# A change to a kernel

A Trainium2 kernel in Tile for eight cores. Each change is traced through the code before it is run; then its result is given, and at the end why.

## The inputs

From the reference program:

~~~python
kernel_name = 'mk_adaln_d1_jaxref_r8_479349'
_drawn_inputs = setup_float32
def setup_float32(seed: int=0):
    np.random.seed(seed)
    _w = jnp.asarray
    def _L0_attn_setup():
        import jax, jax.numpy as jnp
        import numpy as np
        B, S, H = (4, 256, 256)
        key = jax.random.key(0)
        k1, k2, k3 = jax.random.split(key, 3)
        xav_qkv = float(np.sqrt(6.0 / (H + 3 * H)))
        xav_out = float(np.sqrt(6.0 / (H + H)))
        return {'hidden_states': jax.random.normal(k1, (B, S, H), dtype=jnp.float32), 'w_qkv': jax.random.uniform(k2, (3 * H, H), minval=-xav_qkv, maxval=xav_qkv, dtype=jnp.float32), 'b_qkv': jnp.zeros((3 * H,), dtype=jnp.float32), 'w_out': jax.random.uniform(k3, (H, H), minval=-xav_out, maxval=xav_out, dtype=jnp.float32), 'b_out': jnp.zeros((H,), dtype=jnp.float32)}
    _L0_attn_in = _L0_attn_setup()
    def _L0_ffn_setup():
        import jax, jax.numpy as jnp
        import numpy as np
        GROUP_SIZE = 64
        def ternary_quant(w_fp32, g=GROUP_SIZE):
            w = w_fp32.astype(jnp.bfloat16)
            w_g = w.reshape(-1, g)
            scale = jnp.clip(jnp.mean(jnp.abs(w_g), axis=-1, keepdims=True), 1e-08, None)
            q = jnp.clip(jnp.round(w_g / scale), -1, 1)
            w_hat = (q * scale).reshape(w.shape)
            return w + jax.lax.stop_gradient(w_hat - w)
        def rms_norm(x):
            eps = jnp.finfo(x.dtype).eps.astype(jnp.float32)
            xf = x.astype(jnp.float32)
            inv = jax.lax.rsqrt(jnp.mean(xf * xf, axis=-1, keepdims=True) + eps)
            return (xf * inv).astype(x.dtype)
        key = jax.random.key(0)
        k1, k2, k3 = jax.random.split(key, 3)
        B, S, D = (2, 256, 256)
        H = 4 * D
        x = jax.random.normal(k1, (B, S, D), dtype=jnp.float32).astype(jnp.bfloat16)
        w_gate_up = jax.random.normal(k2, (2 * H, D), dtype=jnp.float32) * 0.02
        w_proj = jax.random.normal(k3, (D, H), dtype=jnp.float32) * 0.02
        return {'x': x, 'w_gate_up': w_gate_up, 'w_proj': w_proj}
    _L0_ffn_in = _L0_ffn_setup()
    _L0_c = _w((lambda *s: np.random.randn(*s).astype(np.float32) * 0.05)(2, 256))
    _L0_wmod = _w((lambda *s: np.random.randn(*s).astype(np.float32) * 0.05)(256, 6 * 256) * 256 ** (-0.5))
    _d = {'L0_attn_hidden_states': _L0_attn_in['hidden_states'], 'L0_attn_w_qkv': _L0_attn_in['w_qkv'], 'L0_attn_b_qkv': _L0_attn_in['b_qkv'], 'L0_attn_w_out': _L0_attn_in['w_out'], 'L0_attn_b_out': _L0_attn_in['b_out'], 'L0_ffn_w_gate_up': _L0_ffn_in['w_gate_up'], 'L0_ffn_w_proj': _L0_ffn_in['w_proj'], 'L0_c': _L0_c, 'L0_wmod': _L0_wmod}
    _x0 = _d['L0_attn_hidden_states']
    _d['L0_attn_hidden_states'] = jax.random.normal(jax.random.fold_in(jax.random.key(0), 1), (2, 512, 256), dtype=_x0.dtype)
    del _x0
    return _d
def setup_float32(seed=0):
    import zlib
    import numpy as np
    out = dict(_drawn_inputs(seed))
    spreads = {'L0_attn_b_qkv': (0.0, 0.333), 'L0_attn_b_out': (0.0, 0.338)}
    factors = {}
    for name, (base, spread) in spreads.items():
        noise = np.random.default_rng([zlib.crc32(name.encode()), seed]).standard_normal(out[name].shape)
        drawn = base * np.exp(spread * noise) if base else spread * noise
        out[name] = jnp.asarray(drawn.astype(out[name].dtype))
    for name, factor in factors.items():
        out[name] = (out[name] * factor).astype(out[name].dtype)
    return out
def setup_inputs():
    return {k: jnp.asarray(v).astype(jnp.bfloat16) for k, v in setup_float32(0).items()}
~~~

## The kernel

This version passes the check below.

~~~python
from contextlib import ExitStack
import concourse.bass as bass
from concourse import mybir
from concourse.libnrt import PhysicalAddress, get_dma_mask_from_physical, logical_to_physical_core_id
from concourse.masks import make_identity
BF = mybir.dt.bfloat16
F32 = mybir.dt.float32
I16 = mybir.dt.int16
ALU = mybir.AluOpType
AF = mybir.ActivationFunctionType
X = mybir.AxisListType.X
E = mybir.EngineType
def input_shard_spec():
    return {
        "L0_attn_hidden_states": ("core_a", None, None),
        "L0_c": ("core_a", None),
        "L0_ffn_w_gate_up": (("core_a", "core_b", "hbm"), None),
        "L0_ffn_w_proj": (None, ("core_a", "core_b", "hbm")),
    }
def kernel(tc, ins, outs):
    nc = tc.nc
    x, c = ins["L0_attn_hidden_states"], ins["L0_c"]
    wqkv, bqkv = ins["L0_attn_w_qkv"], ins["L0_attn_b_qkv"]
    wout, bout = ins["L0_attn_w_out"], ins["L0_attn_b_out"]
    wgu, wpj, wmod = ins["L0_ffn_w_gate_up"], ins["L0_ffn_w_proj"], ins["L0_wmod"]
    out = outs[0]
    T, V_, S_, G_, Y_ = nc.tensor, nc.vector, nc.scalar, nc.gpsimd, nc.sync
    with (
        tc.sbuf_pool(name="sb", bufs=1) as sb,
        tc.psum_pool(name="ps", bufs=1) as pp,
        ExitStack() as gather,
    ):
        def bank(b, dt=F32):
            return pp.tile([128, 512 if dt == F32 else 1024], dt, name="b%d" % b, tag="b%d" % b)
        def t(shape, dt, name):
            return sb.tile(shape, dt, name=name)
        x_all = t([128, 4, 256], BF, "x_all")
        wn = t([128, 768], BF, "wn")
        cT = t([128, 2], BF, "cT")
        wm = [t([128, 2, w], BF, "wm%d" % i) for i, w in enumerate((512, 256, 768))]
        wq = t([128, 6, 256], BF, "wq")
        wo = t([128, 2, 256], BF, "wo")
        brow = t([8, 128], BF, "brow")
        bq = t([128, 8], BF, "bq")
        ident = t([128, 128], BF, "ident")
        ones = t([128, 128], BF, "ones")
        epst = t([128, 2], F32, "epst")
        c0011 = t([128, 6], F32, "c0011")
        dmy = t([128, 512], BF, "dmy")
        dps = [bank(7)]
        def warm(n, w=512):
            for _ in range(n):
                T.matmul(dps[0][:, 0:w], lhsT=dmy[:, 0:128], rhs=dmy[:, 0:w], start=True, stop=True)
        yn = t([128, 3, 256], BF, "yn")
        yf = t([128, 4, 256], BF, "yf")
        wmr = wmod[:, :].rearrange("(k p) n -> p k n", p=128)
        wqr = wqkv[:, :].rearrange("(j p) d -> p j d", p=128)
        xr = x[0, :, :].rearrange("(p t) d -> p t d", p=128)
        with tc.manual_schedule(engines={E.PE, E.DVE, E.Activation, E.Pool, E.SP}):
            Y_.dma_start(out=x_all[:, 0:2, :], in_=xr[:, 0:2, :])
            S_.dma_start(out=x_all[:, 2:4, :], in_=xr[:, 2:4, :])
            Y_.dma_start(out=cT[:], in_=c[0, :].rearrange("(k p) -> p k", p=128))
            S_.dma_start(out=wq[:, 0:4, :], in_=wqr[:, 0:4, :])
            Y_.dma_start(out=wm[0][:], in_=wmr[:, :, 0:512])
            Y_.dma_start(out=wo[:], in_=wout[:, :].rearrange("(j p) d -> p j d", p=128))
            Y_.dma_start(out=wq[:, 4:6, :], in_=wqr[:, 4:6, :])
            Y_.dma_start(out=wm[1][:], in_=wmr[:, :, 512:768])
            Y_.dma_start(out=wn[:, 0:512].rearrange("p (a d) -> p a d", a=2), in_=wgu[:, :].rearrange("(a p) d -> p a d", p=128))
            Y_.dma_start(out=wn[:, 512:768].rearrange("p (a d) -> p a d", a=2), in_=wpj[:, :].rearrange("(a p) d -> p a d", p=128))
            Y_.dma_start(out=wm[2][:], in_=wmr[:, :, 768:1536])
            S_.preload_act_table_set("natural_log_exp_and_others")
            V_.memset(dmy[:], 0.0)
            V_.memset(ones[:], 1.0)
            V_.memset(yn[:], 0.0)
            V_.memset(c0011[:], 0.0)
            V_.memset(c0011[:, 2:4], 1.0)
            make_identity(nc, ident[:])
            G_.dma_start(out=brow[0:6, :], in_=bqkv[:].rearrange("(k p) -> k p", p=128))
            G_.dma_start(out=brow[6:8, :], in_=bout[:].rearrange("(k p) -> k p", p=128))
            G_.memset(epst[:, 0:1], 1e-5)
            G_.memset(epst[:, 1:2], 1.1920928955078125e-07)
            G_.memset(yf[:], 0.0)
            pid_pe = T.partition_id()
            warm(5)
            st = t([128, 4, 6], F32, "st")
            mv = t([128, 2, 2], F32, "mv")
            mv23 = [t([128, 2], F32, "mv%d" % i) for i in (2, 3)]
            rs = [t([128, w], F32, "rs%d" % i) for i, w in enumerate((2, 1, 1))]
            rl = t([128, 2], F32, "rl")
            rl23 = [t([128, 1], F32, "rl%d" % i) for i in (2, 3)]
            n1 = t([128, 4, 256], BF, "n1")
            ce = t([128, 2], F32, "ce")
            sc = t([128, 2], BF, "sc")
            V_.bn_stats(st[:, 0, :], x_all[:, 0, :])
            V_.bn_stats(st[:, 1, :], x_all[:, 1, :])
            V_.bn_aggr(mv[:, 0, :], st[:, 0, :])
            V_.bn_aggr(mv[:, 1, :], st[:, 1, :])
            S_.activation(ce[:], cT[:], AF.Exp, scale=-1.0)
            S_.activation(ce[:], ce[:], AF.Ln, bias=1.0)
            S_.activation(rl[:, 0:2], mv[:, 0:2, 1], AF.Ln, bias=epst[:, 0:1])
            S_.activation(ce[:], ce[:], AF.Exp, scale=-1.0)
            S_.activation(rs[0][:], rl[:, 0:2], AF.Exp, scale=-0.5)
            G_.tensor_tensor(sc[:], ce[:], cT[:], ALU.mult)
            V_.bn_stats(st[:, 2, :], x_all[:, 2, :])
            V_.bn_stats(st[:, 3, :], x_all[:, 3, :])
            V_.bn_aggr(mv23[0][:], st[:, 2, :])
            V_.bn_aggr(mv23[1][:], st[:, 3, :])
            for i in range(2):
                S_.activation(rl23[i][:], mv23[i][:, 1:2], AF.Ln, bias=epst[:, 0:1])
            for i in range(2):
                S_.activation(rs[1 + i][:], rl23[i][:], AF.Exp, scale=-0.5)
            upb = bank(1, BF)
            ap_ = bank(0)
            for m in range(2):
                for k in range(2):
                    T.matmul(ap_[:, m * 256:(m + 1) * 256], lhsT=wq[:, k, m * 128:(m + 1) * 128], rhs=wq[:, 2 + k, :], start=k == 0, stop=k == 1)
            As = t([128, 2, 256], BF, "As")
            S_.copy(As[:], ap_[:].rearrange("p (m d) -> p m d", m=2))
            tp, tpo = [bank(2, BF), bank(7, BF)], [bank(3, BF), bank(6, BF)]
            for i in range(4):
                V_.tensor_scalar(n1[:, i, :], x_all[:, i, :], mv[:, i, 0:1] if i < 2 else mv23[i - 2][:, 0:1], rs[0][:, i:i + 1] if i < 2 else rs[i - 1][:], ALU.subtract, ALU.mult)
            def ntr(i):
                for k in range(2):
                    T.transpose(tp[k][:, i * 128:(i + 1) * 128], n1[:, i, k * 128:(k + 1) * 128], ident[:])
            md = [t([128, 4], F32, "md0"), t([128, 6], F32, "md1")]
            gs = [t([128, 2], F32, "gs%d" % b) for b in range(2)]
            gm = [t([128, 2], F32, "gm%d" % b) for b in range(2)]
            gg = [t([128, 2], BF, "gg%d" % b) for b in range(2)]
            ugs = t([128, 2], F32, "ugs")
            def mod(dst, w, n):
                for j in range(n):
                    for k in range(2):
                        T.matmul(dst[:, j:j + 1], lhsT=w[:, k, j * 128:(j + 1) * 128], rhs=sc[:, k:k + 1], start=k == 0, stop=k == 1)
            def sh(b, k):
                return md[b][:, k:k + 1]
            def scl(b, k):
                return md[b][:, 2 + k:3 + k]
            def gate(b, raw):
                G_.tensor_scalar(gs[b][:], raw, 0.0, 0.5, ALU.is_ge, ALU.subtract)
                G_.tensor_tensor(gm[b][:], raw, gs[b][:], ALU.mult)
                G_.tensor_scalar(gm[b][:], gm[b][:], 0.125, 4.0, ALU.max, ALU.mult)
                G_.tensor_tensor(gg[b][:], gs[b][:], gm[b][:], ALU.mult)
            mp0 = bank(4)
            mod(mp0, wm[0], 4)
            ntr(0)
            wtp = bank(5, BF)
            for j in range(2):
                for k in range(2):
                    T.transpose(wtp[:, k * 256 + j * 128:k * 256 + (j + 1) * 128], wo[:, j, k * 128:(k + 1) * 128], ident[:])
            for k in range(2):
                T.transpose(tpo[k][:, 0:128], n1[:].rearrange("p t d -> p (t d)")[:, bass.ds((pid_pe % 4) * 256 + k * 128, 128)], ident[:])
            ntr(1)
            T.transpose(upb[:, 0:8], brow[:, :], ident[0:8, 0:8])
            ntr(2)
            ntr(3)
            V_.tensor_tensor(md[0][:], mp0[:, 0:4], c0011[:, 0:4], ALU.add)
            woT = t([128, 2, 256], BF, "woT")
            V_.tensor_copy(woT[:], wtp[:, 0:512].rearrange("p (k o) -> p k o", k=2))
            hq = [t([128, 128], BF, "hq%d" % k) for k in range(2)]
            hT = [t([128, 512], BF, "hT%d" % k) for k in range(2)]
            V_.tensor_scalar(hq[0][:], tpo[0][:, 0:128], scl(0, 0), sh(0, 0), ALU.mult, ALU.add)
            S_.activation(hq[1][:], tpo[1][:, 0:128], AF.Identity, scale=scl(0, 1), bias=sh(0, 1))
            V_.tensor_copy(bq[:], upb[:, 0:8])
            V_.tensor_scalar(hT[1][:], tp[1][:, 0:512], scl(0, 1), sh(0, 1), ALU.mult, ALU.add)
            S_.activation(hT[0][:], tp[0][:, 0:512], AF.Identity, scale=scl(0, 0), bias=sh(0, 0))
            bp_ = bank(5)
            def bmm(m):
                for k in range(2):
                    T.matmul(bp_[:, m * 256:(m + 1) * 256], lhsT=wq[:, 4 + k, m * 128:(m + 1) * 128], rhs=woT[:, k, :], start=k == 0, stop=k == 1)
            bmm(0)
            up_ = bank(1)
            qp = [bank(0), bank(3)]
            for m in range(2):
                for k in range(2):
                    T.matmul(qp[m][:, 0:128], lhsT=As[:, k, m * 128:(m + 1) * 128], rhs=hq[k][:], start=k == 0, stop=k == 1)
                if m == 0:
                    for m_ in range(2):
                        for k in range(2):
                            T.matmul(up_[:, m_:m_ + 1], lhsT=wq[:, 2 + k, m_ * 128:(m_ + 1) * 128], rhs=bq[:, k:k + 1], start=k == 0, stop=k == 1)
            bmm(1)
            ug = bank(4)
            mod(ug, wm[1], 2)
            V_.tensor_copy(ugs[:], up_[:, 0:2])
            qT = [t([128, 128], BF, "qT%d" % m) for m in range(2)]
            for m in range(2):
                V_.tensor_scalar(qT[m][:], qp[m][:, 0:128], ugs[:, m:m + 1], 0.0625, ALU.add, ALU.mult)
            Bs = t([128, 2, 256], BF, "Bs")
            for m in range(2):
                S_.copy(Bs[:, m, :], bp_[:, m * 256:(m + 1) * 256])
            V_.tensor_scalar(gs[0][:], ug[:, 0:2], 0.0, 0.5, ALU.is_ge, ALU.subtract)
            V_.tensor_tensor(gm[0][:], ug[:, 0:2], gs[0][:], ALU.mult)
            V_.tensor_scalar(gm[0][:], gm[0][:], 0.125, 4.0, ALU.max, ALU.mult)
            gsum = [t([128, 4], F32, "gsum%d" % i) for i in range(3)]
            gsc = [t([128, 4], F32, "gsc%d" % i) for i in range(3)]
            gri = [t([128, 4], F32, "gri%d" % i) for i in range(3)]
            qu = [t([128, 256], BF, "qu%d" % i) for i in range(3)]
            qr = [t([128, 256], BF, "qr%d" % i) for i in range(3)]
            wr = [t([128, 256], BF, "wr%d" % i) for i in range(3)]
            wsh = [t([128, 256], BF, "wsh%d" % i) for i in range(3)]
            def grp(z):
                return z.rearrange("p (g e) -> p g e", e=64)
            def gmean(e, i):
                e.tensor_reduce(gsum[i][:], grp(wn[:, i * 256:(i + 1) * 256]), X, ALU.add, apply_absolute_value=True)
            def ginv(i):
                V_.tensor_scalar(gsc[i][:], gsum[i][:], 1.0 / 64, 1e-8, ALU.mult, ALU.max)
                V_.reciprocal(gri[i][:], gsc[i][:])
            def gdiv(i):
                G_.tensor_tensor(grp(qu[i][:]), grp(wn[:, i * 256:(i + 1) * 256]), gri[i][:].broadcast_to([128, 4, 64]), ALU.mult)
            def ground(i):
                V_.tensor_scalar(qu[i][:], qu[i][:], -1.0, 1.0, ALU.max, ALU.min)
                V_.tensor_scalar(qr[i][:], qu[i][:], 12582912.0, 12582912.0, ALU.add, ALU.subtract)
            def gscale(i):
                G_.tensor_tensor(grp(wr[i][:]), grp(qr[i][:]), gsc[i][:].broadcast_to([128, 4, 64]), ALU.mult)
            gmean(V_, 0)
            V_.tensor_tensor(gg[0][:], gs[0][:], gm[0][:], ALU.mult)
            ginv(0)
            gdiv(0)
            gmean(V_, 1)
            ginv(1)
            sp_ = bank(6)
            T.matmul(sp_[:], lhsT=qT[0][:], rhs=hT[0][:], start=True, stop=False)
            T.matmul(sp_[:], lhsT=qT[1][:], rhs=hT[1][:], start=False, stop=True)
            bro = bank(0)
            for k in range(2):
                T.matmul(bro[0:1, 0:256], lhsT=bq[:, 4 + k:5 + k], rhs=woT[:, k, :], start=k == 0, stop=False)
            for k in range(2):
                T.matmul(bro[0:1, k * 128:(k + 1) * 128], lhsT=bq[:, 6 + k:7 + k], rhs=ident[:], start=False, stop=k == 1)
            brs = t([1, 256], BF, "brs")
            S_.copy(brs[:], bro[0:1, 0:256])
            nm = t([128, 1], F32, "nm")
            ground(0)
            V_.tensor_reduce(nm[:], sp_[:], X, ALU.max, negate=True)
            gscale(0)
            gdiv(1)
            vp = [bank(2), bank(7)]
            vs = [t([128, 2, 256], BF, "vs%d" % h) for h in range(2)]
            def vmm(i):
                z = vp[i // 2][:, (i % 2) * 256:(i % 2 + 1) * 256]
                for k in range(2):
                    T.matmul(z, lhsT=hT[k][:, i * 128:(i + 1) * 128], rhs=Bs[:, k, :], start=k == 0, stop=False)
                T.matmul(z, lhsT=ones[0:1, :], rhs=brs[:], start=False, stop=True)
            vmm(0)
            gap = bank(1)
            for k in range(2):
                T.matmul(gap[:, k * 128:(k + 1) * 128], lhsT=gg[0][:, k:k + 1].broadcast_to([128, 128]), rhs=ident[:], start=True, stop=True)
            vmm(1)
            GA = t([128, 256], F32, "GA")
            S_.copy(GA[:], gap[:, 0:256])
            mp1 = bank(5)
            mod(mp1, wm[2], 6)
            vmm(2)
            vmm(3)
            P = [t([128, 256], BF, "P%d" % h) for h in range(2)]
            PT = [t([128, 256], BF, "PT%d" % h) for h in range(2)]
            ptp = [bank(3, BF), bank(4, BF)]
            def ptr(h):
                for i in range(2):
                    T.transpose(ptp[h][:, i * 128:(i + 1) * 128], P[h][:, i * 128:(i + 1) * 128], ident[:])
            for h in range(2):
                S_.activation(P[h][:], sp_[:, h * 256:(h + 1) * 256], AF.Exp, bias=nm[:])
            for h in range(2):
                V_.tensor_tensor(vs[h][:], vp[h][:].rearrange("p (i d) -> p i d", i=2), GA[:].rearrange("p (i d) -> p i d", i=1).broadcast_to([128, 2, 256]), ALU.mult)
                if h == 0:
                    ground(1)
            gscale(1)
            wtq = bank(0, BF)
            def wtr(i):
                for k in range(2):
                    T.transpose(wtq[:, i * 256 + k * 128:i * 256 + (k + 1) * 128], wr[i][:, k * 128:(k + 1) * 128], ident[:])
            wtr(0)
            ptr(0)
            ptr(1)
            S_.copy(wsh[0][:], wtq[:, 0:256])
            S_.copy(PT[0][:], ptp[0][:, 0:256])
            V_.tensor_copy(PT[1][:], ptp[1][:, 0:256])
            wallg = [t([128, 8, 256], BF, "wallg%d" % a) for a in range(2)]
            wallp = t([128, 8, 256], BF, "wallp")
            cc = gather.enter_context(tc.collective(replica_groups=[list(range(8))], shared_outs=[wallg[0][:], wallg[1][:], wallp[:]], sems=3))
            def spread(i, dst):
                return cc.remote_dma_broadcast_einops(dst[:], wsh[i][:], remote_sem=cc.sems[i], repeat="R p f -> S p R f")
            incs = [spread(0, wallg[0])]
            xo = bank(1)
            T.matmul(xo[:, 0:256], lhsT=ident[:], rhs=x_all[:].rearrange("p t d -> p (t d)")[:, bass.ds((pid_pe % 4) * 256, 256)], start=True, stop=True)
            wtr(1)
            op_, rp = bank(6), bank(2)
            def pvm(i):
                T.matmul(op_[:, 0:256], lhsT=PT[i // 2][:, (i % 2) * 128:(i % 2 + 1) * 128], rhs=vs[i // 2][:, i % 2, :], start=i == 0, stop=i == 3)
            pvm(0)
            pvm(1)
            for i in range(4):
                T.matmul(rp[:, 0:1], lhsT=PT[i // 2][:, (i % 2) * 128:(i % 2 + 1) * 128], rhs=ones[:, 0:1], start=i == 0, stop=i == 3)
            pvm(2)
            pvm(3)
            rsum = t([128, 1], F32, "rsum")
            S_.copy(wsh[1][:], wtq[:, 256:512])
            incs.append(spread(1, wallg[1]))
            xb = t([128, 256], F32, "xb")
            S_.copy(xb[:], xo[:, 0:256])
            V_.tensor_tensor(md[1][:], mp1[:, 0:6], c0011[:], ALU.add)
            V_.reciprocal(rsum[:], rp[:, 0:1])
            gate(1, md[1][:, 4:6])
            dps[0] = bank(7)
            warm(5)
            gmean(V_, 2)
            ginv(2)
            x2 = t([128, 256], F32, "x2")
            V_.scalar_tensor_tensor(x2[:], op_[:, 0:256], rsum[:], xb[:], ALU.mult, ALU.add)
            gdiv(2)
            st2 = t([128, 6], F32, "st2")
            mv2 = t([128, 2], F32, "mv2")
            rs2 = t([128, 1], F32, "rs2")
            S_.preload_act_table_set("abs_reciprocal_sqrt_and_small")
            gbp = bank(3)
            for k in range(2):
                T.matmul(gbp[:, k * 128:(k + 1) * 128], lhsT=gg[1][:, k:k + 1].broadcast_to([128, 128]), rhs=ident[:], start=True, stop=True)
            GB = t([128, 256], F32, "GB")
            V_.bn_stats(st2[:], x2[:])
            V_.bn_aggr(mv2[:], st2[:])
            S_.activation(rs2[:], mv2[:, 1:2], AF.Abs_reciprocal_sqrt, bias=epst[:, 0:1])
            S_.copy(GB[:], gbp[:, 0:256])
            S_.preload_act_table_set("silu_and_others")
            n2 = [t([128, 128], BF, "n2%d" % k) for k in range(2)]
            ground(2)
            gscale(2)
            wtr(2)
            for k in range(2):
                V_.tensor_scalar(n2[k][:], x2[:, k * 128:(k + 1) * 128], mv2[:, 0:1], rs2[:], ALU.subtract, ALU.mult)
            V_.tensor_copy(wsh[2][:], wtq[:, 512:768])
            incs.append(spread(2, wallp))
            warm(3)
            t2 = [bank(2, BF), bank(4, BF)]
            for k in range(2):
                T.transpose(t2[k][:, 0:128], n2[k][:], ident[:])
            h2T = [t([128, 128], BF, "h2T%d" % k) for k in range(2)]
            for k in range(2):
                V_.tensor_scalar(h2T[k][:], t2[k][:, 0:128], scl(1, k), sh(1, k), ALU.mult, ALU.add)
            for i, w in enumerate((*wallg, wallp)):
                cc.wait_inc(cc.sems[i], incs[i], acquire=[w[:]])
            gather.close()
            hid = [t([128, 2, 128], BF, "hid%d" % q) for q in range(4)]
            sg = [t([128, 2, 128], F32, "sg%d" % q) for q in range(4)]
            def gmm(pt, base, q, i, k):
                T.matmul(pt[:, i * 128:(i + 1) * 128], lhsT=wallg[q // 2][:, base + 2 * (q % 2) + i, k * 128:(k + 1) * 128], rhs=h2T[k][:], start=k == 0, stop=k == 1)
            def gu(base, q, b):
                pt = bank(b)
                for i in range(2):
                    for k in range(2):
                        gmm(pt, base, q, i, k)
                return pt
            def pv(z):
                return z[:, 0:256].rearrange("p (j t) -> p j t", j=2)
            hsq = [t([128, 2, 128], BF, "hsq%d" % q) for q in range(4)]
            def mul(q, up):
                V_.tensor_tensor(hid[q][:], sg[q][:], pv(up), ALU.mult)
            def silu(q, gp):
                S_.activation(sg[q][:], pv(gp), AF.Silu)
            first = [(bank(b), base, q) for b, base, q in ((0, 0, 0), (1, 4, 0), (3, 0, 1), (5, 4, 1))]
            for pt, base, q in first:
                gmm(pt, base, q, 0, 0)
            for pt, base, q in first:
                gmm(pt, base, q, 0, 1)
                gmm(pt, base, q, 1, 0)
                gmm(pt, base, q, 1, 1)
                if base == 0:
                    silu(q, pt)
                else:
                    mul(q, pt)
            for q in (0, 1):
                V_.tensor_tensor(hsq[q][:], hid[q][:], hid[q][:], ALU.mult)
            g2, g3 = gu(0, 2, 6), gu(0, 3, 7)
            silu(2, g2)
            silu(3, g3)
            u2, u3 = gu(4, 2, 0), gu(4, 3, 1)
            V_.tensor_tensor(hid[2][:], sg[2][:], pv(u2), ALU.mult)
            V_.tensor_tensor(hid[3][:], sg[3][:], pv(u3), ALU.mult)
            for q in (2, 3):
                V_.tensor_tensor(hsq[q][:], hid[q][:], hid[q][:], ALU.mult)
            S_.preload_act_table_set("abs_reciprocal_sqrt_and_small")
            yy, ssp = bank(4), bank(2)
            def sumsq(q):
                for j in range(2):
                    T.matmul(ssp[:, 0:1], lhsT=hsq[q][:, j, :], rhs=ones[:, 0:1], start=q + j == 0, stop=q + j == 4)
            def ymm(q):
                for j in range(2):
                    T.matmul(yy[:, 0:256], lhsT=hid[q][:, j, :], rhs=wallp[:, 2 * (2 * (q % 2) + j) + q // 2, :], start=q + j == 0, stop=q + j == 4)
            ymm(0)
            ymm(1)
            ymm(2)
            sumsq(0)
            sumsq(1)
            ymm(3)
            sumsq(2)
            sumsq(3)
            rr = t([128, 1], F32, "rr")
            S_.activation(rr[:], ssp[:, 0:1], AF.Abs_reciprocal_sqrt, bias=epst[:, 1:2], scale=1.0 / 1024)
            yt = t([128, 256], F32, "yt")
            V_.tensor_tensor(yt[:], yy[:, 0:256], GB[:], ALU.mult)
            yo = t([128, 256], BF, "yo")
            V_.scalar_tensor_tensor(yo[:], yt[:], rr[:], x2[:], ALU.mult, ALU.add)
        outr = out[:, :, :].rearrange("b (p r) d -> b p r d", p=128)
        nc.sync.dma_start(out=outr[0][:, 0, :], in_=yo[:])
        with tc.collective(replica_groups=[list(range(8))], shared_outs=[yn[:], yf[:]], sems=2) as cc:
            sn, sf = cc.sems
            for arm in tc.SwitchCoreId([E.Pool], n=256):
                rank = arm.logical % 8
                phys = [logical_to_physical_core_id(arm.logical - rank + r, arm.node_id_4, trn_type="TRN2") for r in range(8)]
                masks = [get_dma_mask_from_physical(p, phys[0]) for p in phys]
                to = PhysicalAddress.from_phys(phys[0], node_id=arm.node_id_4)
                to = dict(pid=to.pnc, routing_id=to.rid, dma_engine_mask=masks[rank])
                if 0 < rank < 4:
                    cc.remote_dma(yn[:, rank - 1, :], yo[:], remote_sem=sn, **to)
                elif rank >= 4:
                    cc.remote_dma(yf[:, rank - 4, :], yo[:], remote_sem=sf, **to)
                if rank == 0:
                    cc.wait_entry_barrier(synchronizes=[yn[:], yf[:]])
                    cc.wait_inc(sn, sum(bin(m).count("1") for m in masks[1:4]), acquire=[yn[:]])
                    cc.wait_inc(sf, sum(bin(m).count("1") for m in masks[4:8]), acquire=[yf[:]])
        nc.sync.dma_start(out=outr[0][:, 1:4, :], in_=yn[:])
        nc.sync.dma_start(out=outr[1], in_=yf[:])
~~~

## The check

Each version is built for the chip and then run in the instruction-level simulator with its race detector on. The run must end, and the outputs must be finite and agree with the reference within bounds. A version can fail by a data race, a semaphore race, a deadlock, NaN or inf, wrong values, a read of memory that it has not written, or a refusal by the build. The simulator fills memory that was never written with NaN and refuses most reads of bytes that still belong to an earlier tile. Tile gives a tile its slot at its first write; tiles of one tag take their slots in the order in which the code first writes them, while other ready work may be reordered; a deadlock over slots is found when the kernel is built.

## Change 1, to the kernel above

~~~diff
--- before.py
+++ after.py
@@ -45,6 +45,7 @@
         ident = t([128, 128], BF, "ident")
         ones = t([128, 128], BF, "ones")
         epst = t([128, 2], F32, "epst")
+        hot = t([128, 2], BF, "hot")
         c0011 = t([128, 6], F32, "c0011")
         dmy = t([128, 512], BF, "dmy")
         dps = [bank(7)]
@@ -60,17 +61,20 @@
             Y_.dma_start(out=x_all[:, 0:2, :], in_=xr[:, 0:2, :])
             S_.dma_start(out=x_all[:, 2:4, :], in_=xr[:, 2:4, :])
             Y_.dma_start(out=cT[:], in_=c[0, :].rearrange("(k p) -> p k", p=128))
+            S_.dma_start(out=wn[:, 0:512].rearrange("p (a d) -> p a d", a=2), in_=wgu[:, :].rearrange("(a p) d -> p a d", p=128))
             S_.dma_start(out=wq[:, 0:4, :], in_=wqr[:, 0:4, :])
             Y_.dma_start(out=wm[0][:], in_=wmr[:, :, 0:512])
             Y_.dma_start(out=wo[:], in_=wout[:, :].rearrange("(j p) d -> p j d", p=128))
+            Y_.dma_start(out=wm[1][:], in_=wmr[:, :, 512:768])
             Y_.dma_start(out=wq[:, 4:6, :], in_=wqr[:, 4:6, :])
-            Y_.dma_start(out=wm[1][:], in_=wmr[:, :, 512:768])
-            Y_.dma_start(out=wn[:, 0:512].rearrange("p (a d) -> p a d", a=2), in_=wgu[:, :].rearrange("(a p) d -> p a d", p=128))
             Y_.dma_start(out=wn[:, 512:768].rearrange("p (a d) -> p a d", a=2), in_=wpj[:, :].rearrange("(a p) d -> p a d", p=128))
             Y_.dma_start(out=wm[2][:], in_=wmr[:, :, 768:1536])
             S_.preload_act_table_set("natural_log_exp_and_others")
             V_.memset(dmy[:], 0.0)
             V_.memset(ones[:], 1.0)
+            V_.memset(hot[:], 0.0)
+            V_.memset(hot[0:64, 0:1], 1.0)
+            V_.memset(hot[64:128, 1:2], 1.0)
             V_.memset(yn[:], 0.0)
             V_.memset(c0011[:], 0.0)
             V_.memset(c0011[:, 2:4], 1.0)
@@ -109,6 +113,13 @@
                 S_.activation(rl23[i][:], mv23[i][:, 1:2], AF.Ln, bias=epst[:, 0:1])
             for i in range(2):
                 S_.activation(rs[1 + i][:], rl23[i][:], AF.Exp, scale=-0.5)
+            gsc = [t([128, w], F32, "gsc%d" % i) for i, w in enumerate((8, 4))]
+            gri = [t([128, w], F32, "gri%d" % i) for i, w in enumerate((8, 4))]
+            absw = t([128, 512], BF, "absw")
+            tqg = bank(6, BF)
+            for j in range(4):
+                T.transpose(tqg[:, j * 128:(j + 1) * 128], wn[:, j * 128:(j + 1) * 128], ident[:])
+            S_.activation(absw[:], tqg[:, 0:512], AF.Abs)
             upb = bank(1, BF)
             ap_ = bank(0)
             for m in range(2):
@@ -140,116 +151,112 @@
                 G_.tensor_tensor(gm[b][:], raw, gs[b][:], ALU.mult)
                 G_.tensor_scalar(gm[b][:], gm[b][:], 0.125, 4.0, ALU.max, ALU.mult)
                 G_.tensor_tensor(gg[b][:], gs[b][:], gm[b][:], ALU.mult)
-            mp0 = bank(4)
+            msc = bank(4)
+            mp0, gps, ug, up_, wbv = (msc[:, 32 * i:32 * i + w] for i, w in enumerate((4, 8, 2, 2, 2)))
+            ntr(0)
+            ntr(1)
             mod(mp0, wm[0], 4)
-            ntr(0)
+            T.transpose(upb[:, 0:8], brow[:, :], ident[0:8, 0:8])
+            for j in range(4):
+                T.matmul(gps[:, 2 * j:2 * j + 2], lhsT=absw[:, j * 128:(j + 1) * 128], rhs=hot[:], start=True, stop=True)
             wtp = bank(5, BF)
+            for k in range(2):
+                T.transpose(tpo[k][:, 0:128], n1[:].rearrange("p t d -> p (t d)")[:, bass.ds((pid_pe % 4) * 256 + k * 128, 128)], ident[:])
             for j in range(2):
                 for k in range(2):
                     T.transpose(wtp[:, k * 256 + j * 128:k * 256 + (j + 1) * 128], wo[:, j, k * 128:(k + 1) * 128], ident[:])
-            for k in range(2):
-                T.transpose(tpo[k][:, 0:128], n1[:].rearrange("p t d -> p (t d)")[:, bass.ds((pid_pe % 4) * 256 + k * 128, 128)], ident[:])
-            ntr(1)
-            T.transpose(upb[:, 0:8], brow[:, :], ident[0:8, 0:8])
             ntr(2)
             ntr(3)
-            V_.tensor_tensor(md[0][:], mp0[:, 0:4], c0011[:, 0:4], ALU.add)
+            for m in range(2):
+                for k in range(2):
+                    T.matmul(up_[:, m:m + 1], lhsT=wq[:, 2 + k, m * 128:(m + 1) * 128], rhs=bq[:, k:k + 1], start=k == 0, stop=k == 1)
+            V_.tensor_tensor(md[0][:], mp0, c0011[:, 0:4], ALU.add)
+            V_.tensor_copy(bq[:], upb[:, 0:8])
+            V_.tensor_scalar(gsc[0][:], gps, 1.0 / 64, 1e-8, ALU.mult, ALU.max)
             woT = t([128, 2, 256], BF, "woT")
-            V_.tensor_copy(woT[:], wtp[:, 0:512].rearrange("p (k o) -> p k o", k=2))
+            V_.reciprocal(gri[0][:], gsc[0][:])
             hq = [t([128, 128], BF, "hq%d" % k) for k in range(2)]
             hT = [t([128, 512], BF, "hT%d" % k) for k in range(2)]
             V_.tensor_scalar(hq[0][:], tpo[0][:, 0:128], scl(0, 0), sh(0, 0), ALU.mult, ALU.add)
             S_.activation(hq[1][:], tpo[1][:, 0:128], AF.Identity, scale=scl(0, 1), bias=sh(0, 1))
-            V_.tensor_copy(bq[:], upb[:, 0:8])
+            V_.tensor_copy(woT[:], wtp[:, 0:512].rearrange("p (k o) -> p k o", k=2))
+            V_.tensor_copy(ugs[:], up_)
             V_.tensor_scalar(hT[1][:], tp[1][:, 0:512], scl(0, 1), sh(0, 1), ALU.mult, ALU.add)
             S_.activation(hT[0][:], tp[0][:, 0:512], AF.Identity, scale=scl(0, 0), bias=sh(0, 0))
             bp_ = bank(5)
             def bmm(m):
                 for k in range(2):
                     T.matmul(bp_[:, m * 256:(m + 1) * 256], lhsT=wq[:, 4 + k, m * 128:(m + 1) * 128], rhs=woT[:, k, :], start=k == 0, stop=k == 1)
-            bmm(0)
-            up_ = bank(1)
             qp = [bank(0), bank(3)]
             for m in range(2):
                 for k in range(2):
                     T.matmul(qp[m][:, 0:128], lhsT=As[:, k, m * 128:(m + 1) * 128], rhs=hq[k][:], start=k == 0, stop=k == 1)
-                if m == 0:
-                    for m_ in range(2):
-                        for k in range(2):
-                            T.matmul(up_[:, m_:m_ + 1], lhsT=wq[:, 2 + k, m_ * 128:(m_ + 1) * 128], rhs=bq[:, k:k + 1], start=k == 0, stop=k == 1)
+            mod(ug, wm[1], 2)
+            bmm(0)
             bmm(1)
-            ug = bank(4)
-            mod(ug, wm[1], 2)
-            V_.tensor_copy(ugs[:], up_[:, 0:2])
             qT = [t([128, 128], BF, "qT%d" % m) for m in range(2)]
             for m in range(2):
                 V_.tensor_scalar(qT[m][:], qp[m][:, 0:128], ugs[:, m:m + 1], 0.0625, ALU.add, ALU.mult)
             Bs = t([128, 2, 256], BF, "Bs")
             for m in range(2):
                 S_.copy(Bs[:, m, :], bp_[:, m * 256:(m + 1) * 256])
-            V_.tensor_scalar(gs[0][:], ug[:, 0:2], 0.0, 0.5, ALU.is_ge, ALU.subtract)
-            V_.tensor_tensor(gm[0][:], ug[:, 0:2], gs[0][:], ALU.mult)
-            V_.tensor_scalar(gm[0][:], gm[0][:], 0.125, 4.0, ALU.max, ALU.mult)
-            gsum = [t([128, 4], F32, "gsum%d" % i) for i in range(3)]
-            gsc = [t([128, 4], F32, "gsc%d" % i) for i in range(3)]
-            gri = [t([128, 4], F32, "gri%d" % i) for i in range(3)]
-            qu = [t([128, 256], BF, "qu%d" % i) for i in range(3)]
+            gsum = t([128, 4], F32, "gsum")
+            qu = [t([128, 256], F32, "qu%d" % i) for i in range(3)]
+            qm = t([128, 256], F32, "qm")
             qr = [t([128, 256], BF, "qr%d" % i) for i in range(3)]
             wr = [t([128, 256], BF, "wr%d" % i) for i in range(3)]
             wsh = [t([128, 256], BF, "wsh%d" % i) for i in range(3)]
             def grp(z):
                 return z.rearrange("p (g e) -> p g e", e=64)
-            def gmean(e, i):
-                e.tensor_reduce(gsum[i][:], grp(wn[:, i * 256:(i + 1) * 256]), X, ALU.add, apply_absolute_value=True)
-            def ginv(i):
-                V_.tensor_scalar(gsc[i][:], gsum[i][:], 1.0 / 64, 1e-8, ALU.mult, ALU.max)
-                V_.reciprocal(gri[i][:], gsc[i][:])
+            def per_group(z, i):
+                return (z[0][:, i * 4:i * 4 + 4] if i < 2 else z[1][:]).broadcast_to([128, 4, 64])
             def gdiv(i):
-                G_.tensor_tensor(grp(qu[i][:]), grp(wn[:, i * 256:(i + 1) * 256]), gri[i][:].broadcast_to([128, 4, 64]), ALU.mult)
-            def ground(i):
-                V_.tensor_scalar(qu[i][:], qu[i][:], -1.0, 1.0, ALU.max, ALU.min)
-                V_.tensor_scalar(qr[i][:], qu[i][:], 12582912.0, 12582912.0, ALU.add, ALU.subtract)
+                G_.tensor_tensor(grp(qu[i][:]), grp(wn[:, i * 256:(i + 1) * 256]), per_group(gri, i), ALU.mult)
+            def ground1(i):
+                V_.tensor_scalar(qu[i][:], qu[i][:], -1.0, 12582912.0, ALU.max, ALU.add)
+            def ground2(i):
+                V_.tensor_scalar(qr[i][:], qu[i][:], 12582912.0, 1.0, ALU.subtract, ALU.min)
             def gscale(i):
-                G_.tensor_tensor(grp(wr[i][:]), grp(qr[i][:]), gsc[i][:].broadcast_to([128, 4, 64]), ALU.mult)
-            gmean(V_, 0)
-            V_.tensor_tensor(gg[0][:], gs[0][:], gm[0][:], ALU.mult)
-            ginv(0)
+                G_.tensor_tensor(grp(wr[i][:]), grp(qr[i][:]), per_group(gsc, i), ALU.mult)
             gdiv(0)
-            gmean(V_, 1)
-            ginv(1)
+            gdiv(1)
+            V_.tensor_scalar(gs[0][:], ug, 0.0, 0.5, ALU.is_ge, ALU.subtract)
+            ground1(0)
+            V_.tensor_tensor(gm[0][:], ug, gs[0][:], ALU.mult)
+            ground2(0)
+            V_.scalar_tensor_tensor(gg[0][:], gm[0][:], 0.125, gs[0][:], ALU.max, ALU.mult)
+            gscale(0)
             sp_ = bank(6)
             T.matmul(sp_[:], lhsT=qT[0][:], rhs=hT[0][:], start=True, stop=False)
             T.matmul(sp_[:], lhsT=qT[1][:], rhs=hT[1][:], start=False, stop=True)
-            bro = bank(0)
-            for k in range(2):
-                T.matmul(bro[0:1, 0:256], lhsT=bq[:, 4 + k:5 + k], rhs=woT[:, k, :], start=k == 0, stop=False)
-            for k in range(2):
-                T.matmul(bro[0:1, k * 128:(k + 1) * 128], lhsT=bq[:, 6 + k:7 + k], rhs=ident[:], start=False, stop=k == 1)
-            brs = t([1, 256], BF, "brs")
-            S_.copy(brs[:], bro[0:1, 0:256])
             nm = t([128, 1], F32, "nm")
-            ground(0)
             V_.tensor_reduce(nm[:], sp_[:], X, ALU.max, negate=True)
-            gscale(0)
-            gdiv(1)
+            ground1(1)
+            ground2(1)
+            gscale(1)
             vp = [bank(2), bank(7)]
             vs = [t([128, 2, 256], BF, "vs%d" % h) for h in range(2)]
             def vmm(i):
                 z = vp[i // 2][:, (i % 2) * 256:(i % 2 + 1) * 256]
                 for k in range(2):
-                    T.matmul(z, lhsT=hT[k][:, i * 128:(i + 1) * 128], rhs=Bs[:, k, :], start=k == 0, stop=False)
-                T.matmul(z, lhsT=ones[0:1, :], rhs=brs[:], start=False, stop=True)
+                    T.matmul(z, lhsT=hT[k][:, i * 128:(i + 1) * 128], rhs=Bs[:, k, :], start=k == 0, stop=k == 1)
             vmm(0)
             gap = bank(1)
             for k in range(2):
                 T.matmul(gap[:, k * 128:(k + 1) * 128], lhsT=gg[0][:, k:k + 1].broadcast_to([128, 128]), rhs=ident[:], start=True, stop=True)
             vmm(1)
             GA = t([128, 256], F32, "GA")
-            S_.copy(GA[:], gap[:, 0:256])
-            mp1 = bank(5)
-            mod(mp1, wm[2], 6)
+            S_.activation(GA[:], gap[:, 0:256], AF.Copy, scale=4.0)
             vmm(2)
             vmm(3)
+            for j in range(2):
+                for k in range(2):
+                    T.matmul(wbv[:, j:j + 1], lhsT=woT[:, k, j * 128:(j + 1) * 128], rhs=bq[:, 4 + k:5 + k], start=k == 0, stop=k == 1)
+            gbc = t([128, 2], F32, "gbc")
+            gbi = t([128, 2], BF, "gbi")
+            mp1 = bank(5)
+            for _ in range(2):
+                T.matmul(mp1[:], lhsT=dmy[:, 0:128], rhs=dmy[:], start=True, stop=True)
             P = [t([128, 256], BF, "P%d" % h) for h in range(2)]
             PT = [t([128, 256], BF, "PT%d" % h) for h in range(2)]
             ptp = [bank(3, BF), bank(4, BF)]
@@ -260,19 +267,19 @@
                 S_.activation(P[h][:], sp_[:, h * 256:(h + 1) * 256], AF.Exp, bias=nm[:])
             for h in range(2):
                 V_.tensor_tensor(vs[h][:], vp[h][:].rearrange("p (i d) -> p i d", i=2), GA[:].rearrange("p (i d) -> p i d", i=1).broadcast_to([128, 2, 256]), ALU.mult)
-                if h == 0:
-                    ground(1)
-            gscale(1)
+            V_.tensor_tensor(gbc[:], wbv, bq[:, 6:8], ALU.add)
+            G_.tensor_tensor(gbi[:], gbc[:], gg[0][:], ALU.mult)
             wtq = bank(0, BF)
             def wtr(i):
                 for k in range(2):
                     T.transpose(wtq[:, i * 256 + k * 128:i * 256 + (k + 1) * 128], wr[i][:, k * 128:(k + 1) * 128], ident[:])
             wtr(0)
             ptr(0)
+            mod(mp1, wm[2], 6)
             ptr(1)
-            S_.copy(wsh[0][:], wtq[:, 0:256])
             S_.copy(PT[0][:], ptp[0][:, 0:256])
             V_.tensor_copy(PT[1][:], ptp[1][:, 0:256])
+            S_.copy(wsh[0][:], wtq[:, 0:256])
             wallg = [t([128, 8, 256], BF, "wallg%d" % a) for a in range(2)]
             wallp = t([128, 8, 256], BF, "wallp")
             cc = gather.enter_context(tc.collective(replica_groups=[list(range(8))], shared_outs=[wallg[0][:], wallg[1][:], wallp[:]], sems=3))
@@ -280,7 +287,11 @@
                 return cc.remote_dma_broadcast_einops(dst[:], wsh[i][:], remote_sem=cc.sems[i], repeat="R p f -> S p R f")
             incs = [spread(0, wallg[0])]
             xo = bank(1)
-            T.matmul(xo[:, 0:256], lhsT=ident[:], rhs=x_all[:].rearrange("p t d -> p (t d)")[:, bass.ds((pid_pe % 4) * 256, 256)], start=True, stop=True)
+            id4 = t([128, 128], BF, "id4")
+            G_.tensor_scalar(id4[:], ident[:], 4.0, None, ALU.mult)
+            T.matmul(xo[:, 0:256], lhsT=ident[:], rhs=x_all[:].rearrange("p t d -> p (t d)")[:, bass.ds((pid_pe % 4) * 256, 256)], start=True, stop=False)
+            for k in range(2):
+                T.matmul(xo[:, k * 128:(k + 1) * 128], lhsT=gbi[:, k:k + 1].broadcast_to([128, 128]), rhs=id4[:], start=False, stop=k == 1)
             wtr(1)
             op_, rp = bank(6), bank(2)
             def pvm(i):
@@ -301,8 +312,9 @@
             gate(1, md[1][:, 4:6])
             dps[0] = bank(7)
             warm(5)
-            gmean(V_, 2)
-            ginv(2)
+            V_.tensor_reduce(gsum[:], grp(wn[:, 512:768]), X, ALU.add, apply_absolute_value=True)
+            V_.tensor_scalar(gsc[1][:], gsum[:], 1.0 / 64, 1e-8, ALU.mult, ALU.max)
+            V_.reciprocal(gri[1][:], gsc[1][:])
             x2 = t([128, 256], F32, "x2")
             V_.scalar_tensor_tensor(x2[:], op_[:, 0:256], rsum[:], xb[:], ALU.mult, ALU.add)
             gdiv(2)
@@ -320,7 +332,8 @@
             S_.copy(GB[:], gbp[:, 0:256])
             S_.preload_act_table_set("silu_and_others")
             n2 = [t([128, 128], BF, "n2%d" % k) for k in range(2)]
-            ground(2)
+            ground1(2)
+            ground2(2)
             gscale(2)
             wtr(2)
             for k in range(2):
~~~

### Trace

1. The hunks in order.
 - A new SBUF tile `hot` of [128,2].
 - Input DMAs are reordered: `wn[:, 0:512]` moves to the ACT queue and `wm[1]` goes ahead of `wq[:, 4:6]`. `hot` gets three memsets.
 - `gsc` and `gri` become widths 8 and 4. `absw` is new. `tqg` (bank 6) takes four transposes of `wn` and ACT takes the Abs.
 - Bank 4 becomes `msc`, sliced into `mp0, gps, ug, up_, wbv`. PE order changes: `ntr(0)`, `ntr(1)`, `mod`, the `brow` transpose, four `gps` matmuls, the `tpo` and `wtp` transposes, `ntr(2)`, `ntr(3)`, then the `up_` matmuls. DVE: `md[0]`, `bq`, `gsc[0]`, `gri[0]`, later `woT` and `ugs`.
 - `bmm(0)` and `mod(ug, wm[1], 2)` move. `up_` leaves bank 1.
 - Quantisation is rewritten (`ground1`, `ground2`), with `qu` now F32. `qm` is allocated.
 - `bro` and `brs` go, and `vmm` loses its bias matmul. `GA` gets scale 4. `wbv`, `gbc` and `gbi` are new.
 - `mp1` gets two dummy matmuls, and `mod(mp1)` sits between `ptr(0)` and `ptr(1)`.
 - `id4` is new, and `xo` accumulates two extra matmuls.
 - The third weight group uses `gsum`, `gsc[1]` and `gri[1]`.

2. DMA order. Does any reader lose its writer? `wn[:, 0:512]` is written by the ACT-queue DMA before the `tqg` transposes, and `wn[:, 512:768]` by the SP-queue DMA before the last reduce. All are traced ahead of their readers, and Tile derives the semaphores from that order, so this closes.

3. `hot`: 0.0 over all 128 partitions, then 1.0 in `[0:64, 0:1]` and `[64:128, 1:2]`. Every byte is written before `rhs=hot[:]`. The starts 0 and 64 are quadrant starts.

4. Group means. For j=0, `tqg[:, 0:128]` holds feature by row. `absw[:, 0:128]` as lhsT against `hot` gives [row, 2], the sums over features 0..63 and 64..127. j=3 writes `gps[:, 6:8]`, which are the groups of columns 384..511. `per_group(gri, 1)` takes columns 4..7, that is columns 256..511. The indices agree.

5. Bank 6 order: `tqg`, `tpo[1]`, `sp_`, `op_`, `g2`. The Abs that reads `tqg` comes before the first `tpo[1]` write, and `hq[1]` reads `tpo[1]` before `sp_`. No cycle appears.

6. Shared bank 4. Does a `start=True` matmul damage a neighbouring group? The PSUM page of the Trainium skill says `first_mm` clears the bits of the whole bank on the written quadrants but leaves the data. Each column's k=0, k=1 pair runs adjacently on PE, so no group is open across another's start. `md[0]` reads `msc[:, 0:4]`, `gps` is columns 32..39, `ug` 64..65, `up_` 96..97 and `wbv` 128..129. The finished values survive. The DVE reads of this bank against PE writes are ordered by bank tracking within one tile.

7. The `up_` matmuls. In the new text the loop after `ntr(3)` is
 `T.matmul(up_[:, m:m + 1], lhsT=wq[:, 2 + k, m * 128:(m + 1) * 128], rhs=bq[:, k:k + 1], ...)`.
 Who has written `bq` by then? The earlier lines naming it are only `bq = t([128, 8], BF, "bq")`, an allocation without a write. `T.transpose(upb[:, 0:8], brow[:, :], ...)` writes `upb`, another tile. The only writer of `bq` is `V_.tensor_copy(bq[:], upb[:, 0:8])`, and it stands after the loop, behind the `md[0]` add.

8. Could scheduling cure that? Dependencies follow the traced order. A read traced before a write yields at most write-after-read: the copy must wait for the matmul, never the reverse. The region is `tc.manual_schedule(engines={E.PE, E.DVE, ...})`, and nothing printed adds an edge from the copy to the matmuls. First trip m=0, k=0 reads `bq[:, 0:1]`; the last, m=1, k=1, reads `bq[:, 1:2]`. All four trips read bytes with no earlier write.
 In the old text the copy preceded `bmm(0)` and the `up_` loop followed it, so the order was right there. Bank 4's PE-to-DVE edges do not help either: with `md[0]` traced after the loop, DVE waits on PE, which makes the copy later still.

9. How does it show? `bq` has no slot until its first write, so this read is of a tile that holds nothing. The pool has `bufs=1` and the name `bq` goes to one tile, so no earlier tile of that tag lies there. If the build lets it through, the bytes are unwritten, which the simulator fills with NaN; the product would go to `up_`, then `ugs`, then both `qT`. Either way the first event is the read of never-written memory.

10. Remaining places. `ground1` clamps below at -1 and adds 12582912 in F32; `ground2` subtracts it and takes min with 1. Rounding before the upper clamp gives the same ternary value. `qm` is never read.

11. Gate scale. The factor 4 left `gm[0]`. `GA` restores it with `scale=4.0` and the bias path with `id4`. Consistent.

12. V bias. Softmax rows sum to one, so the V bias contributes `wout·bv` per output, which `wbv` computes, and `bq[:, 6:8]` adds the output bias. `gbc` reads `wbv` on DVE before `ptr(1)` first writes `ptp[1]` in bank 4, and that transpose follows on the tag. GPSIMD reads `gbc`, `gg[0]` and `ident`, all SBUF; the Trainium skill bars it from PSUM, and none of its operands are there.

13. `xo`: the first matmul starts over 256 columns, and the two halves accumulate on set bits. `stop` only at the last is harmless. In `mp1` the two dummies are overwritten by `start=True` pairs in `mod`.

14. Weighing. Every space, bank and arithmetic place examined closes. The `up_` loop reading `bq` ahead of its only writer does not, and it holds on every schedule. It is met early, before any value could be compared. NaN in `up_` would be only a consequence. The forecast is a failure by a read of unwritten memory.

Verdict before the run: it reads memory that it has not written, or goes out of bounds (chance of passing: 3 in 100).

### Result

The version read memory that it had not written, or went out of bounds.

~~~text
concourse.bass_interp.WorkerFailure: Worker process crashed during simulation: 1 (exit code 1), 2 (exit code 1), 3 (exit code 1), 4 (exit code 1), 5 (exit code 1), 6 (exit code 1), 7 (exit code 1), 8 (exit code 1)
Worker 1 raised RuntimeError: Attempt to read data for sbuf tensor bq_109 (id: 15) accessed memory that's uninitialized
(The other workers' errors are in this exception's `raised`, and on stderr.)
~~~

## Trying a fix

Step 7 found this fault: the message's sbuf tensor `bq_109` is the `bq` that the `up_` loop reads ahead of its only writer. A repair must trace `V_.tensor_copy(bq[:], upb[:, 0:8])` before that loop; moving the loop keeps the PE order. No other printed reader precedes that copy.

~~~diff
--- before.py
+++ after.py
@@ -168,9 +168,9 @@
             ntr(2)
             ntr(3)
-            for m in range(2):
-                for k in range(2):
-                    T.matmul(up_[:, m:m + 1], lhsT=wq[:, 2 + k, m * 128:(m + 1) * 128], rhs=bq[:, k:k + 1], start=k == 0, stop=k == 1)
             V_.tensor_tensor(md[0][:], mp0, c0011[:, 0:4], ALU.add)
             V_.tensor_copy(bq[:], upb[:, 0:8])
+            for m in range(2):
+                for k in range(2):
+                    T.matmul(up_[:, m:m + 1], lhsT=wq[:, 2 + k, m * 128:(m + 1) * 128], rhs=bq[:, k:k + 1], start=k == 0, stop=k == 1)
             V_.tensor_scalar(gsc[0][:], gps, 1.0 / 64, 1e-8, ALU.mult, ALU.max)
             woT = t([128, 2, 256], BF, "woT")
~~~

The four matmuls now depend on the copy, which needs only `upb`, already written earlier on PE. `md[0]` waits for earlier bank 4 writes, and the `gsc[0]` read follows the loop, so PE and DVE form no cycle. No tile or bank is added. The remaining risk is a fault hidden so far: the shared bank 4, the F32 quotients or the folded bias. Each closes on reading, so a pass is likely. Chance of passing: 88 in 100.

The patched version passed the check.

The run confirms that the build and the simulator accept the loop after the copy; the patched version was not run on a chip. The patch cures the fault with the one edge the data need. It gives up only the early place of the `up_` matmuls, ahead of the copy, where they could not be right. The `qp` matmuls behind them read `hq[0]`, which DVE fills after `bq` in any case. The loop could also stand below `V_.reciprocal(gri[0][:], gsc[0][:])`, so that the `gsc[0]` read of bank 4 does not wait for it.

## Why change 1 failed

The deciding rule is from the language: dependencies follow the order in which the code writes the accesses. A read written before the write never waits for it.

In the starting kernel the same copy stood ahead of the `up_` loop, and that order protected it.

A chip would be harmed as well: by the code, the matmuls take whatever the SBUF bytes hold, which corrupts `up_`, `ugs` and both `qT`. That is not run.

The trace in hindsight. The forecast was right, for the right cause. Step 7 decided it by asking who writes `bq` before the loop, and step 8 closed the escape through scheduling; both hold.

Step 9 left open whether the build would refuse a tile without a slot; the result settles that it builds and the simulator refuses the read. Step 8's edge from `md[0]` was a side remark and carries no weight. The bank 4, gate-scale and bias doubts of steps 6, 11 and 12 are settled for the check, within its bounds, by the patched version, which differs only in the loop's place.

To carry over. When a change moves a block of instructions earlier in a Tile kernel, list the writers whose data each operand needs and confirm that they still stand above the block, because a read written first never waits for a later write.
